# A change to a kernel

A Trainium2 kernel in Tile. Each change is traced through the code before it is run; then its result is given, and at the end why.

## The reference

~~~python
import numpy as np
import jax
import jax.numpy as jnp
def _softmax(x, axis=-1):
    return jax.nn.softmax(x, axis=axis)
def _gelu(x):
    return jax.nn.gelu(x, approximate=True)
def _silu(x):
    return jax.nn.silu(x)
def _sigmoid(x):
    return jax.nn.sigmoid(x)
def _layernorm(x, axis=-1, eps=1e-05):
    m = jnp.mean(x, axis=axis, keepdims=True)
    v = jnp.var(x, axis=axis, keepdims=True)
    return (x - m) / jnp.sqrt(v + eps)
def _scatter_add(tgt, idx, src, axis=0):
    return tgt.at[idx].add(src)
def _segment_sum(src, seg, n):
    return jax.ops.segment_sum(src, seg, n)
kernel_name = 'mk_gnn_ffn_d1_gnn_r8_933d51'
def setup_inputs(seed: int=0):
    np.random.seed(seed)
    _w = jnp.asarray
    def _rec_inputs():
        import jax
        import jax.numpy as jnp
        _gk = jax.random.key(seed)
        x = -8.776e-05 + 1 * jax.random.normal(jax.random.fold_in(_gk, 1), (1250, 512), jnp.float32)
        src = jax.random.randint(jax.random.fold_in(_gk, 2), (20000,), 0, 1250, jnp.int32)
        dst = jax.random.randint(jax.random.fold_in(_gk, 3), (20000,), 0, 1250, jnp.int32)
        _o = jnp.argsort(dst, stable=True)
        src = src[_o]
        dst = dst[_o]
        return (x, src, dst)
    x, src, dst = _rec_inputs()
    def _L0_gnn_setup():
        import jax, jax.numpy as jnp
        import numpy as np
        N_NODES = 1250
        N_EDGES = 20000
        D_IN = 512
        D_OUT = 512
        LEAKY_SLOPE = 0.01
        EPS = 1e-12
        key = jax.random.key(seed)
        k1, k2, k3, k4, k5, k6 = jax.random.split(key, 6)
        x = jax.random.normal(k1, (N_NODES, D_IN), dtype=jnp.float32)
        src = jax.random.randint(k2, (N_EDGES,), 0, N_NODES, dtype=jnp.int64)
        dst = jax.random.randint(k3, (N_EDGES,), 0, N_NODES, dtype=jnp.int64)
        scale = 1.0 / np.sqrt(D_IN)
        W_self = jax.random.normal(k4, (D_IN, D_OUT), dtype=jnp.float32) * scale
        W_neigh = jax.random.normal(k5, (D_IN, D_OUT), dtype=jnp.float32) * scale
        b = jax.random.normal(k6, (D_OUT,), dtype=jnp.float32) * scale
        return {'x': x, 'src': src, 'dst': dst, 'W_self': W_self, 'W_neigh': W_neigh, 'b': b}
    _L0_gnn_all = _L0_gnn_setup()
    _L0_gnn_in = {k: v for k, v in _L0_gnn_all.items() if k in ('W_self', 'W_neigh', 'b')}
    del _L0_gnn_all
    def _L0_ffn_setup():
        import jax, jax.numpy as jnp
        import numpy as np
        DIM = 512
        FFN_DIM = 1408
        GROUP = 128
        EPS = 1e-05
        def _quantize_weight(w, group_size):
            o, i = w.shape
            wg = w.reshape(o, i // group_size, group_size)
            scale = jnp.mean(jnp.abs(wg), axis=-1, keepdims=True) + EPS
            wq = jnp.clip(jnp.round(wg / scale), -1.0, 1.0) * scale
            return wq.reshape(o, i)
        def _bitlinear(x, w, group_size=GROUP):
            wq = w + jax.lax.stop_gradient(_quantize_weight(w, group_size) - w)
            return jnp.einsum('bsd,fd->bsf', x, wq)
        key = jax.random.key(seed)
        k_x, k_g, k_u, k_d = jax.random.split(key, 4)
        x = jax.random.normal(k_x, (8, 512, DIM), dtype=jnp.float32)
        sd_in = 1.0 / np.sqrt(DIM)
        sd_ffn = 1.0 / np.sqrt(FFN_DIM)
        w_gate = jax.random.normal(k_g, (FFN_DIM, DIM), dtype=jnp.float32) * sd_in
        w_up = jax.random.normal(k_u, (FFN_DIM, DIM), dtype=jnp.float32) * sd_in
        w_down = jax.random.normal(k_d, (DIM, FFN_DIM), dtype=jnp.float32) * sd_ffn
        return {'x': x, 'w_gate': w_gate, 'w_up': w_up, 'w_down': w_down}
    _L0_ffn_all = _L0_ffn_setup()
    _L0_ffn_in = {k: v for k, v in _L0_ffn_all.items() if k in ('w_gate', 'w_up', 'w_down')}
    del _L0_ffn_all
    return {'x': x, 'src': src, 'dst': dst, 'L0_gnn_W_self': _L0_gnn_in['W_self'], 'L0_gnn_W_neigh': _L0_gnn_in['W_neigh'], 'L0_gnn_b': _L0_gnn_in['b'], 'L0_ffn_w_gate': _L0_ffn_in['w_gate'], 'L0_ffn_w_up': _L0_ffn_in['w_up'], 'L0_ffn_w_down': _L0_ffn_in['w_down']}
def reference(x, src, dst, L0_gnn_W_self, L0_gnn_W_neigh, L0_gnn_b, L0_ffn_w_gate, L0_ffn_w_up, L0_ffn_w_down):
    import jax
    import jax.numpy as jnp
    def _L0_gnn_ref(x, src, dst, W_self, W_neigh, b):
        import jax, jax.numpy as jnp
        import numpy as np
        N_NODES = 1250
        N_EDGES = 20000
        D_IN = 512
        D_OUT = 512
        LEAKY_SLOPE = 0.01
        EPS = 1e-12
        msg_sum = jax.ops.segment_sum(x[src], dst, num_segments=N_NODES)
        deg = jax.ops.segment_sum(jnp.ones((src.shape[0],), x.dtype), dst, num_segments=N_NODES)
        neigh = msg_sum / jnp.maximum(deg, 1.0)[:, None]
        h = x @ W_self + neigh @ W_neigh + b
        h = jnp.where(h >= 0, h, LEAKY_SLOPE * h)
        norm = jnp.sqrt(jnp.sum(h * h, axis=1, keepdims=True))
        return h / jnp.maximum(norm, EPS)
    def _L0_ffn_ref(x, w_gate, w_up, w_down):
        import jax, jax.numpy as jnp
        import numpy as np
        DIM = 512
        FFN_DIM = 1408
        GROUP = 128
        EPS = 1e-05
        def _quantize_weight(w, group_size):
            o, i = w.shape
            wg = w.reshape(o, i // group_size, group_size)
            scale = jnp.mean(jnp.abs(wg), axis=-1, keepdims=True) + EPS
            wq = jnp.clip(jnp.round(wg / scale), -1.0, 1.0) * scale
            return wq.reshape(o, i)
        def _bitlinear(x, w, group_size=GROUP):
            wq = w + jax.lax.stop_gradient(_quantize_weight(w, group_size) - w)
            return jnp.einsum('bsd,fd->bsf', x, wq)
        gate = _bitlinear(x, w_gate)
        up = _bitlinear(x, w_up)
        h = jax.nn.silu(gate) * up
        return _bitlinear(h, w_down)
    x = x + _L0_gnn_ref(_layernorm(x, axis=-1), src, dst, L0_gnn_W_self, L0_gnn_W_neigh, L0_gnn_b)
    x = x + _L0_ffn_ref(_layernorm(x, axis=-1)[None], L0_ffn_w_gate, L0_ffn_w_up, L0_ffn_w_down)[0]
    return x
_drawn_inputs = setup_inputs
def setup_inputs(seed=0):
    import zlib
    import numpy as np
    out = dict(_drawn_inputs(seed))
    spreads = {}
    factors = {'L0_gnn_W_neigh': 5.211, 'L0_gnn_b': 8.0}
    for name, (base, spread) in spreads.items():
        noise = np.random.default_rng([zlib.crc32(name.encode()), seed]).standard_normal(out[name].shape)
        drawn = base * np.exp(spread * noise) if base else spread * noise
        out[name] = jnp.asarray(drawn.astype(out[name].dtype))
    for name, factor in factors.items():
        out[name] = (out[name] * factor).astype(out[name].dtype)
    return out
~~~

## The kernel

This version passes the check below.

~~~python
from contextlib import ExitStack
import concourse.bass as bass
import concourse.tile as tile
from concourse import mybir
from concourse._compat import with_exitstack
from concourse.masks import make_identity
F32 = mybir.dt.float32
F32R = mybir.dt.float32r
FP16 = mybir.dt.float16
BF16 = mybir.dt.bfloat16
I32 = mybir.dt.int32
AF = mybir.ActivationFunctionType
ALU = mybir.AluOpType
AX = mybir.AxisListType
PSUM = bass.MemoryType.PSUM
P = 128
N = 1250
E = 20000
D = 512
F = 1408
KC = D // P
FC = F // P
NT = (N + P - 1) // P
ROWS = [min(P, N - j * P) for j in range(NT)]
NG = NT // 2
RUN = [17] * (NT - 1) + [13]
EC = (E + P - 1) // P
EPAD = E + P * max(RUN)
NONE = 4096
XS = 1024.0
GBUF = 8
OC = 6
PRIO = 1500
BLOCKS = ((0, 4), (4, 8), (8, 11))
def merged(*streams):
    steps = []
    for n, (s, a, b) in enumerate(streams):
        total, at = sum(c for c, _ in s) or 1.0, 0.0
        for i, (c, f) in enumerate(s):
            steps.append((a + (b - a) * at / total, n, i, c, f))
            at += c
    return [(c, f) for _, _, _, c, f in sorted(steps, key=lambda t: t[:3])]
@with_exitstack
def gnn_ffn(ctx, tc, x, edges, dst_t, w_self, w_neigh, b, w_gate, w_up, w_down, out):
    nc = tc.nc
    V, S, T, G = nc.vector, nc.scalar, nc.tensor, nc.gpsimd
    one = ctx.enter_context(tc.tile_pool(name="one", bufs=1))
    dram = ctx.enter_context(tc.tile_pool(name="dram", bufs=1, space=bass.MemoryType.DRAM))
    w16 = ctx.enter_context(tc.tile_pool(name="w16", bufs=3))
    h4 = ctx.enter_context(tc.tile_pool(name="h4", bufs=8))
    t2 = ctx.enter_context(tc.tile_pool(name="t2", bufs=4))
    q1 = ctx.enter_context(tc.tile_pool(name="q1", bufs=2))
    gp = ctx.enter_context(tc.tile_pool(name="gp", bufs=GBUF))
    ohp = ctx.enter_context(tc.tile_pool(name="ohp", bufs=4))
    x1p = ctx.enter_context(tc.tile_pool(name="x1p", bufs=4))
    xtp = ctx.enter_context(tc.tile_pool(name="xtp", bufs=2))
    f1 = ctx.enter_context(tc.tile_pool(name="f1", bufs=4))
    sm = ctx.enter_context(tc.tile_pool(name="sm", bufs=4))
    ps = ctx.enter_context(tc.tile_pool(name="ps", bufs=8, space=PSUM))
    def t2k(tag="t2k"):
        return t2.tile([P, D], F32, name=tag, tag=tag, bufs=4)
    def raw2():
        return t2.tile([P, 2, D], F32, name="raw", tag="raw", bufs=3)
    def bank(shape, dt=F32, tag="mm"):
        bufs = {"mm": 2, "gate": 3, "agg": 2, "sm": 1}[tag]
        return ps.tile(shape, dt, name="bank_" + tag, tag=tag, bufs=bufs)
    LN_E = G
    LNS = ((0,), (1, 2, 3), tuple(range(4, NT)))
    SUMS = [V, S] * 6
    CMPS = [V] * FC
    TS = [G] * 3 + [V] * 8
    SCALES = [S, V] * 6
    D_SUM = V
    warm = one.tile([P, 1], F32, name="warm")
    V.memset(warm, 0.0)
    S.activation(warm, warm, AF.Silu)
    dst_i = f1.tile([P, EC], I32, name="dst_i", tag="a")
    identf = one.tile([P, P], F32, name="identf")
    make_identity(nc, identf)
    ident16 = one.tile([P, P], FP16, name="ident16")
    V.tensor_copy(ident16, identf)
    iota_i = f1.tile([P, P], I32, name="iota_i", tag="a")
    G.iota(iota_i, pattern=[[1, P]], base=0, channel_multiplier=0)
    iota16 = one.tile([P, P, OC], FP16, name="iota16")
    V.tensor_copy(iota16, iota_i[:, :, None].to_broadcast([P, P, OC]))
    run_i = one.tile([P, 2], I32, name="run_i")
    G.iota(run_i[:, 0:1], pattern=[[0, 1]], base=0, channel_multiplier=RUN[0])
    G.iota(run_i[:, 1:2], pattern=[[0, 1]], base=0, channel_multiplier=RUN[-1])
    run_f = one.tile([P, 2], F32, name="run_f")
    V.tensor_copy(run_f, run_i)
    ones_f = one.tile([P, P], F32, name="ones_f")
    V.memset(ones_f, 1.0)
    ones16 = one.tile([P, 1], FP16, name="ones16")
    V.memset(ones16, 1.0)
    bias_b = one.tile([P, D], F32, name="bias_b")
    def rsqrt(v, n, e=V):
        bufs = 4 if n <= 2 else 1
        r = sm.tile([P, n], F32, name="rs_r", tag=f"rs_r{n}", bufs=bufs)
        t = sm.tile([P, n], F32, name="rs_t", tag=f"rs_t{n}", bufs=bufs)
        u = sm.tile([P, n], F32, name="rs_u", tag=f"rs_u{n}", bufs=bufs)
        V.tensor_scalar(r.bitcast(I32), v.bitcast(I32), -0.5, float(0x5F3759DF), ALU.mult, ALU.add)
        e.tensor_tensor(t, r, r, ALU.mult)
        e.tensor_tensor(t, t, v, ALU.mult)
        e.tensor_scalar(u, t, 0.375, -1.25, ALU.mult, ALU.add)
        e.tensor_tensor(u, u, t, ALU.mult)
        if e is V:
            V.scalar_tensor_tensor(r, u, 1.875, r, ALU.add, ALU.mult)
        else:
            e.tensor_scalar(u, u, 1.875, None, ALU.add)
            e.tensor_tensor(r, u, r, ALU.mult)
        e.tensor_tensor(t, r, r, ALU.mult)
        e.tensor_tensor(t, t, v, ALU.mult)
        e.tensor_scalar(t, t, -0.5, 1.5, ALU.mult, ALU.add)
        e.tensor_tensor(r, r, t, ALU.mult)
        return r
    def stats(mv, xt):
        st = sm.tile([P, 6], F32, name="bn_st", tag="bn_st")
        V.bn_stats(st, xt)
        V.bn_aggr(mv, st)
    def split_r(dst_hi, dst_lo, src, lo_engine=None):
        S.activation(dst_hi, src, AF.Copy)
        (lo_engine or V).tensor_tensor(dst_lo, src, dst_hi.bitcast(F32), ALU.subtract)
    def load_x(j, tag):
        r = ROWS[j]
        pool = {"x1": x1p, "g": gp, "rl": t2}[tag]
        xt = pool.tile([P, D], F32, name=tag, tag=tag)
        if r < P:
            G.memset(xt, 0.0)
        nc.sync.dma_start(xt[:r], x[j * P:j * P + r, :])
        return xt
    deg = one.tile([P, NT], F32, name="deg")
    ed, dl = [], []
    def windows():
        dst_f = f1.tile([P, EC], F32, name="dst_f", tag="a")
        V.tensor_copy(dst_f, dst_i)
        below = one.tile([P, NT], F32, name="below")
        V.memset(below[:, 0:1], 0.0)
        junk = f1.tile([P, EC], F32, name="junk", tag="a")
        for j in range(1, NT):
            V.tensor_scalar(junk, dst_f, float(j * P), None, ALU.is_lt, ALU.add, accum_out=below[:, j:j + 1])
        start_ps = bank([P, NT])
        T.matmul(start_ps, ones_f, below, start=True, stop=True)
        start_i = one.tile([P, NT], I32, name="start_i")
        V.tensor_scalar(start_i[:, 0:NT - 1], start_ps[:, 0:NT - 1], run_f[:, 0:1], None, ALU.add)
        V.tensor_scalar(start_i[:, NT - 1:NT], start_ps[:, NT - 1:NT], run_f[:, 1:2], None, ALU.add)
        for j in range(NT):
            e = one.tile([P, RUN[j], 2], I32, name=f"ed{j}")
            G.indirect_dma_start(
                out=e.rearrange("p r c -> p (r c)"), out_offset=None, in_=edges,
                in_offset=bass.IndirectOffsetOnAxis(ap=start_i[:, j:j + 1], axis=0))
            ed.append(e)
    def local_dst(j):
        d_ = one.tile([P, RUN[j]], FP16, name=f"dl{j}")
        V.tensor_scalar(d_, ed[j][:, :, 1], float(-j * P), None, ALU.add)
        dl.append(d_)
    def load_gnn(w):
        raws = []
        for k in range(0, KC, 2):
            raw = raw2()
            nc.sync.dma_start(raw, w[k * P:(k + 2) * P, :].rearrange("(k p) d -> p k d", p=P))
            raws.append(raw)
        return raws
    wns = w16.tile([P, 2, KC, 2, D], FP16, name="wns", tag="w16")
    wsc = one.tile([P, 2], F32, name="wsc")
    wun = one.tile([P, 2], F32, name="wun")
    def split_gnn(i, raws, ex):
        ssq = sm.tile([P, 2], F32, name="ssq", tag="ssq")
        for h, raw in enumerate(raws):
            S.activation(wns[:, i, 2 * h:2 * h + 2, 0, :].bitcast(BF16), raw, AF.Square, accum_out=ssq[:, h:h + 1])
        f2 = bank([P, 1])
        for h in range(2):
            T.matmul(f2, ones_f, ssq[:, h:h + 1], start=(h == 0), stop=(h == 1))
        c, ic = wsc[:, i:i + 1], wun[:, i:i + 1]
        V.tensor_scalar(c.bitcast(I32), f2.bitcast(I32), -0.5, float(0x5F3759DF + (13 << 23)), ALU.mult, ALU.add)
        V.tensor_scalar(c.bitcast(I32), c.bitcast(I32), 0x7F800000, None, ALU.bitwise_and)
        V.tensor_scalar(ic.bitcast(I32), c.bitcast(I32), -1.0, float((254 + ex) << 23), ALU.mult, ALU.add)
        for h, raw in enumerate(raws):
            hi, lo = (wns[:, i, 2 * h:2 * h + 2, q, :] for q in range(2))
            S.activation(hi, raw, AF.Copy, scale=c)
            V.scalar_tensor_tensor(lo, raw, c, hi, ALU.mult, ALU.subtract)
        return [wns[:, i, k] for k in range(KC)]
    table = dram.tile([NT * P, 2 * D], FP16, name="table")
    base_d = dram.tile([NT * P, D], F32, name="base_d")
    def mm3(acc, xh, xl, wts, ks, last):
        for k in ks:
            T.matmul(acc, xh(k), wts[k][:, 0, :], start=(k == 0), stop=False)
        for k in ks:
            T.matmul(acc, xl(k), wts[k][:, 0, :], start=False, stop=False)
        for k in ks:
            T.matmul(acc, xh(k), wts[k][:, 1, :], start=False, stop=(k == last))
    def transpose4(src, tag):
        tp = bank([P, KC, P], tag=tag)
        for k in range(KC):
            T.transpose(tp[:, k, :], src[:, k * P:(k + 1) * P], identf)
        return tp
    xnt = {}
    def ln1(js, xts):
        n = len(js)
        mv = sm.tile([P, n, 2], F32, name="l_mv", tag=f"l_mv{n}", bufs=1)
        v = sm.tile([P, n], F32, name="l_v", tag=f"l_v{n}", bufs=1)
        for i in range(n):
            stats(mv[:, i, :], xts[i])
        V.tensor_scalar(v, mv[:, :, 1], 1e-5, None, ALU.add)
        rs = rsqrt(v, n, LN_E)
        LN_E.tensor_scalar(rs, rs, XS, None, ALU.mult)
        for i, j in enumerate(js):
            xn = t2k()
            V.tensor_scalar(xn, xts[i], mv[:, i, 0:1], rs[:, i:i + 1], ALU.subtract, ALU.mult)
            yield j, xn
    def xn_t(j, xn):
        tp = transpose4(xn, "agg")
        if j % 2 == 0:
            pair = h4.tile([P, 2, 2, KC, P], FP16, name="xh", tag="h4")
            xnt[j], xnt[j + 1] = pair[:, 0], pair[:, 1]
        xh = xnt[j]
        S.activation(xh[:, 0], tp, AF.Copy)
        V.tensor_tensor(xh[:, 1], tp, xh[:, 0], ALU.subtract)
    def product(j, wts):
        xh = xnt[j]
        y = bank([P, D], tag="gate")
        mm3(y, lambda k: xh[:, 0, k, :], lambda k: xh[:, 1, k, :], wts, range(KC), KC - 1)
        return y
    def neigh_part(j, wts):
        y = product(j, wts)
        yt = t2.tile([P, 2 * D], FP16, name="yt", tag="rl")
        a = S.activation(yt[:, 0:D], y, AF.Copy, scale=2.0 ** -12)
        v = V.scalar_tensor_tensor(yt[:, D:2 * D], y, 2.0 ** -12, yt[:, 0:D], ALU.mult, ALU.subtract)
        nc.sync.dma_start(table[j * P:(j + 1) * P, :], yt)
        return a.ins, v.ins
    kept = {}
    def self_part(j, wts):
        acc = product(j, wts)
        bt = t2k("rl" if j < 2 else "t2k")
        V.scalar_tensor_tensor(bt, acc, wun[:, 1:2], bias_b, ALU.mult, ALU.add)
        nc.sync.dma_start(base_d[j * P:(j + 1) * P, :], bt)
        kept[j] = bt
    wgt = one.tile([P, KC, F], FP16, name="wgt")
    wut = one.tile([P, 6, F], FP16, name="wut")
    s_all = one.tile([P, FC, 4, 2], F32, name="s_all")
    th_all = one.tile([P, FC, 8], F32, name="th_all")
    sg = one.tile([P, FC, KC], F32, name="sg")
    su = one.tile([P, FC, 2], F32, name="su")
    rf = one.tile([P, FC, 6], FP16, name="rf")
    rs_all = one.tile([P, FC, 6], F32, name="rs_all")
    wdt = []
    raws = {}
    junk16 = one.tile([P, P], BF16, name="junk16")
    def group_sums(raw, n, s, engine):
        if engine is S:
            for g in range(n):
                S.activation(junk16, raw[:, g], AF.Abs, accum_out=s[:, g:g + 1])
        else:
            V.tensor_reduce(s, raw, AX.X, ALU.add, apply_absolute_value=True)
    def grouped(raw):
        return raw.rearrange("p w (g i) -> p (w g) i", i=P)
    def sums(f, engine):
        group_sums(grouped(raws[f]), 2 * KC, s_all[:, f].rearrange("p a b -> p (a b)"), engine)
    def scales(f0, f1_):
        n = f1_ - f0
        s, th = s_all[:, f0:f1_], th_all[:, f0:f1_]
        sf = s.rearrange("p f a b -> p (f a b)")
        V.tensor_scalar(sf, sf, 1.0 / P, 1e-5, ALU.mult, ALU.add)
        V.tensor_scalar(th.rearrange("p f k -> p (f k)"), sf, 0.5, None, ALU.mult)
        ra = sm.tile([P, FC, 2], F32, name="q_ra", tag="q_ra", bufs=2)[:, 0:n]
        V.reciprocal(ra, s[:, :, 2:4, 0])
        V.tensor_scalar(sg[:, f0:f1_].rearrange("p f (a b) -> p f a b", b=2), s[:, :, 0:2], 1.0 / XS, None, ALU.mult)
        r = sm.tile([P, FC, 2], F32, name="q_r", tag="q_r", bufs=2)[:, 0:n]
        e = sm.tile([P, FC, 2], F32, name="q_e", tag="q_e", bufs=2)[:, 0:n]
        V.tensor_tensor(r, s[:, :, 2:4, 1], ra, ALU.mult)
        V.tensor_scalar(e, r, 1.0, None, ALU.max)
        V.tensor_scalar(e.bitcast(I32), e.bitcast(I32), 0x7F800000, None, ALU.bitwise_and)
        V.scalar_tensor_tensor(su[:, f0:f1_], e, 1.0 / (XS * XS), s[:, :, 2:4, 0], ALU.mult, ALU.mult)
        c = rs_all[:, f0:f1_, 0:4:2]
        q = rs_all[:, f0:f1_, 1:4:2]
        V.tensor_scalar(c.bitcast(I32), e.bitcast(I32), -1.0, float(264 << 23), ALU.mult, ALU.add)
        V.tensor_tensor(r, r, c, ALU.mult)
        V.tensor_copy(rf[:, f0:f1_, 0:4:2], c)
        V.tensor_copy(rf[:, f0:f1_, 1:4:2], r)
        V.tensor_copy(q, rf[:, f0:f1_, 1:4:2])
        V.tensor_tensor(rs_all[:, f0:f1_, 4:6], r, q, ALU.subtract)
        V.tensor_copy(rf[:, f0:f1_, 4:6], rs_all[:, f0:f1_, 4:6])
    def codes(raw, n, th, cmp_engine=V, t_engine=V):
        t = q1.tile([P, 2 * KC, P], FP16, name="q_t", tag="q_t")[:, 0:n]
        c = q1.tile([P, 2 * KC, P], FP16, name="q_c", tag="q_c")[:, 0:n]
        S.activation(t, raw, AF.Sign)
        S.activation(raw, raw, AF.Abs)
        cmp_engine.tensor_tensor(c, raw, th.to_broadcast([P, n, P]), ALU.is_gt)
        t_engine.tensor_tensor(t, t, c, ALU.mult)
        return t
    def prep_gate_up(f, cmp_engine=V, t_engine=V, scale_engine=V):
        fs = slice(f * P, (f + 1) * P)
        t = codes(grouped(raws.pop(f)), 2 * KC, th_all[:, f, :, None], cmp_engine, t_engine)
        nc.sync.dma_start(wgt[:, :, fs], t[:, 0:KC], transpose=True)
        w = q1.tile([P, 6, P], FP16, name="q_w", tag="q_w")
        if scale_engine is S:
            for i in range(6):
                S.activation(w[:, i], t[:, KC + (i if i < 4 else 2 * i - 7)], AF.Copy, scale=rs_all[:, f, i:i + 1])
        else:
            V.tensor_tensor(w[:, 0:4], t[:, KC:], rf[:, f, 0:4, None].to_broadcast([P, 4, P]), ALU.mult)
            V.tensor_tensor(w[:, 4:6], t[:, KC + 1::2], rf[:, f, 4:6, None].to_broadcast([P, 2, P]), ALU.mult)
        nc.sync.dma_start(wut[:, :, fs], w, transpose=True)
    DC = [(0, 4), (4, 4), (8, 3)]
    def prep_down(c, o2):
        f0, n = DC[c]
        rt = raw2()
        raw = rt.rearrange("p o d -> p (o d)")[:, 0:2 * n * P]
        nc.sync.dma_start(raw.rearrange("p (o d) -> p o d", o=2),
                          w_down[2 * o2 * P:(2 * o2 + 2) * P, f0 * P:(f0 + n) * P].rearrange("(o p) d -> p o d", p=P))
        raw = raw.rearrange("p (g i) -> p g i", i=P)
        s = sm.tile([P, 2 * KC], F32, name="q_s", tag="q_s")[:, 0:2 * n]
        th = sm.tile([P, 2 * KC], F32, name="q_th", tag="q_th")[:, 0:2 * n]
        group_sums(raw, 2 * n, s, D_SUM)
        V.tensor_scalar(s, s, 1.0 / P, 1e-5, ALU.mult, ALU.add)
        V.tensor_scalar(th, s, 0.5, None, ALU.mult)
        t = codes(raw, 2 * n, th[:, :, None])
        for g in range(2 * n):
            S.activation(raw[:, g], t[:, g], AF.Copy, scale=s[:, g:g + 1])
        if o2 == 0:
            wt = w16.tile([P, KC, 2, D], F32R, name="wt", tag="w16")
            wdt.extend(wt[:, k] for k in range(n))
            wds.append(wt)
        for i in range(2):
            o = 2 * o2 + i
            tp = bank([P, n, P])
            for g in range(n):
                T.transpose(tp[:, g, :], raw[:, i * n + g, :], identf)
            os_ = slice(o * P, (o + 1) * P)
            split_r(wds[c][:, 0:n, 0, os_], wds[c][:, 0:n, 1, os_], tp)
    wds = []
    def onehot(dcols, n):
        oh = ohp.tile([P, P, OC], FP16, name="oh", tag="oh")
        V.tensor_tensor(oh[:, :, 0:n], iota16[:, :, 0:n], dcols[:, None, :].to_broadcast([P, P, n]), ALU.is_equal)
        return oh
    def gather(idx):
        g = gp.tile([P, 2 * D], FP16, name="g", tag="g")
        G.indirect_dma_start(out=g, out_offset=None, in_=table[:, :],
                             in_offset=bass.IndirectOffsetOnAxis(ap=idx, axis=0))
        return g
    chunks = [(j, c) for j in range(NT) for c in range(RUN[j])]
    gs, ohs = {}, {}
    accs = {}
    def need_gather(n):
        while len(gs) <= min(n, len(chunks) - 1):
            j, c = chunks[len(gs)]
            gs[(j, c)] = gather(ed[j][:, c, 0:1])
    def need_onehot(n):
        while len(ohs) <= min(n, len(chunks) - 1):
            j, c = chunks[len(ohs)]
            m = min(OC, RUN[j] - c)
            if c == 0:
                local_dst(j)
            oh = onehot(dl[j][:, c:c + m], m)
            for i in range(m):
                ohs[(j, c + i)] = oh[:, :, i]
    def agg_chunk(n):
        j, c = chunks[n]
        if c == 0:
            accs[j] = (bank([P, D], tag="agg"), bank([P, 1], tag="sm"))
        acc, dg = accs[j]
        need_gather(n + GBUF - 2)
        need_onehot(n)
        g, oh = gs[(j, c)], ohs[(j, c)]
        last = c == RUN[j] - 1
        T.matmul(acc, oh, g[:, 0:D], start=(c == 0), stop=False)
        T.matmul(acc, oh, g[:, D:2 * D], start=False, stop=last)
        T.matmul(dg, oh, ones16, start=(c == 0), stop=last)
        if last:
            V.tensor_copy(deg[:, j:j + 1], dg)
    def node_loads(j):
        bt = t2k("rl")
        nc.sync.dma_start(bt, base_d[j * P:(j + 1) * P, :])
        return bt, load_x(j, "rl")
    def node_h(j, acc, degree, bt, ss):
        rd = sm.tile([P, 1], F32, name="rd", tag="rd")
        V.tensor_scalar(rd, degree, 1.0, None, ALU.max)
        V.reciprocal(rd, rd)
        V.tensor_scalar(rd, rd, wun[:, 0:1], None, ALU.mult)
        h = t2k()
        V.scalar_tensor_tensor(h, acc, rd, bt, ALU.mult, ALU.add)
        V.scalar_tensor_tensor(h, h, 0.01, h, ALU.mult, ALU.max)
        S.activation(bt, h, AF.Square, accum_out=ss)
        return h
    def node_a(hs, xrs, ss):
        n = len(hs)
        V.tensor_scalar(ss, ss, 1e-24, None, ALU.max)
        rn = rsqrt(ss, n)
        mv = sm.tile([P, n, 2], F32, name="n_mv", tag=f"n_mv{n}")
        x1s, xns = [], []
        for i in range(n):
            x1 = x1p.tile([P, D], F32, name="x1", tag="x1")
            V.scalar_tensor_tensor(x1, hs[i], rn[:, i:i + 1], xrs[i], ALU.mult, ALU.add)
            stats(mv[:, i, :], x1)
            x1s.append(x1)
        v = sm.tile([P, n], F32, name="n_v", tag=f"n_v{n}")
        V.tensor_scalar(v, mv[:, :, 1], 1e-5, None, ALU.add)
        rs = rsqrt(v, n)
        V.tensor_scalar(rs, rs, XS, None, ALU.mult)
        for i in range(n):
            xn = t2k()
            V.tensor_scalar(xn, x1s[i], mv[:, i, 0:1], rs[:, i:i + 1], ALU.subtract, ALU.mult)
            xns.append(xn)
        return x1s, xns
    def node_b(xn, xt_g, half, dma):
        sl = slice(half * P, (half + 1) * P)
        if dma:
            xl = q1.tile([P, 2, D], FP16, name="xl", tag="xl")
            S.activation(xl[:, 0], xn, AF.Copy)
            V.tensor_tensor(xl[:, 1], xn, xl[:, 0], ALU.subtract)
            nc.sync.dma_start(xt_g.rearrange("p i k n -> p (i k) n")[:, :, sl], xl.rearrange("p i d -> p (i d)"),
                              transpose=True)
        else:
            tp = transpose4(xn, "agg")
            S.activation(xt_g[:, 0, :, sl], tp, AF.Copy)
            V.tensor_tensor(xt_g[:, 1, :, sl], tp, xt_g[:, 0, :, sl], ALU.subtract)
    def ffn_steps(g, xt_g, x1s):
        n = P + ROWS[2 * g + 1]
        hs, pend = [], []
        def finish():
            f, pu, sl = pend.pop()
            u = f1.tile([P, 2 * P], F32, name="u", tag="u", bufs=2)[:, 0:n]
            S.activation(u, pu[:, 0], AF.Copy, scale=su[:, f, 0:1])
            V.scalar_tensor_tensor(u, pu[:, 1], su[:, f, 1:2], u, ALU.mult, ALU.add)
            hh = sl
            V.tensor_tensor(hh, u, sl, ALU.mult)
            if f % 2 == 0:
                hs.append(h4.tile([P, 2, 2, 2 * P], F32R, name="hp", tag="h4"))
            hp = hs[-1]
            S.activation(hp[:, 0, f % 2, 0:n], hh, AF.Copy)
            return hp[:, 1, f % 2, 0:n], hh, hp[:, 0, f % 2, 0:n].bitcast(F32)
        def chunk(f):
            fs = slice(f * P, (f + 1) * P)
            pg = [bank([P, 2, 2 * P], tag="gate") for _ in range(2)]
            for k in range(KC):
                o = pg[k // 2][:, k % 2, 0:n]
                T.matmul(o, wgt[:, k, fs], xt_g[:, 0, k, 0:n], start=True, stop=False)
                T.matmul(o, wgt[:, k, fs], xt_g[:, 1, k, 0:n], start=False, stop=True)
            a = f1.tile([P, 2 * P], F32, name="a", tag="a")[:, 0:n]
            S.activation(a, pg[0][:, 0, 0:n], AF.Copy, scale=sg[:, f, 0:1])
            lo = finish() if pend else None
            for k in range(1, KC):
                V.scalar_tensor_tensor(a, pg[k // 2][:, k % 2, 0:n], sg[:, f, k:k + 1], a, ALU.mult, ALU.add)
            if lo:
                V.tensor_tensor(*lo, ALU.subtract)
            sl = a
            S.activation(sl, a, AF.Silu)
            pu = bank([P, 2, 2 * P], tag="mm")[:, :, 0:n]
            for h in range(2):
                o, ka, kb = pu[:, h], 2 * h, 2 * h + 1
                T.matmul(o, wut[:, ka, fs], xt_g[:, 0, ka, 0:n], start=True, stop=False)
                T.matmul(o, wut[:, ka, fs], xt_g[:, 1, ka, 0:n], start=False, stop=False)
                T.matmul(o, wut[:, kb, fs], xt_g[:, 0, kb, 0:n], start=False, stop=False)
                T.matmul(o, wut[:, kb, fs], xt_g[:, 1, kb, 0:n], start=False, stop=False)
                T.matmul(o, wut[:, 4 + h, fs], xt_g[:, 0, kb, 0:n], start=False, stop=True)
            pend.append((f, pu, sl))
            if f == FC - 1:
                V.tensor_tensor(*finish(), ALU.subtract)
        dacc = {}
        def down(i, ks):
            j = 2 * g + i
            r = ROWS[j]
            if ks[0] == 0:
                dacc[i] = bank([P, D], tag="mm")[0:r]
            ts = slice(i * P, i * P + r)
            mm3(dacc[i], lambda k: hs[k // 2][:, 0, k % 2, ts], lambda k: hs[k // 2][:, 1, k % 2, ts], wdt, ks, FC - 1)
            if ks[-1] == FC - 1:
                ot = t2k()
                V.tensor_tensor(ot[0:r], dacc[i], x1s[i][0:r], ALU.add)
                nc.sync.dma_start(out[j * P:j * P + r, :], ot[0:r])
        steps = [(2.14, lambda f=f: chunk(f)) for f in range(FC)]
        for i in range(2):
            for ks in ((0, 1, 2), (3, 4, 5), (6, 7, 8), (9, 10)):
                steps.append((0.64 * len(ks), lambda i=i, ks=ks: down(i, ks)))
        return steps
    def run(steps):
        for _, f in steps:
            f()
    xin = [load_x(0, "x1")]
    wn_raw = load_gnn(w_neigh)
    xin += [load_x(j, "x1") for j in range(1, 4)]
    xin += [load_x(j, "g") for j in range(4, NT)]
    nc.sync.dma_start(dst_i, dst_t)
    early = [w16.tile([P, 4, 2, D], F32, name="early", tag="w16") for _ in range(2)]
    ws_raw = []
    def load_early(q):
        fs = slice(q * 4 * P, (q + 1) * 4 * P)
        for i, w in enumerate((w_gate, w_up)):
            nc.sync.dma_start(early[q][:, :, i, :], w[fs, :].rearrange("(f p) d -> p f d", p=P))
        for f in range(4):
            raws[4 * q + f] = early[q][:, f]
    load_early(0)
    with tc.high_priority():
        ready = [r for js in LNS[:2] for r in ln1(js, [xin[j] for j in js])]
    wn = split_gnn(0, wn_raw, 2)
    lns = ln1(LNS[2], [xin[j] for j in LNS[2]])
    xn_t(*ready[0])
    ydone = []
    for j in range(NT):
        if j + 1 < NT:
            xn_t(*ready[j + 1])
        ydone.append(neigh_part(j, wn))
        if j + 4 < NT:
            ready.append(next(lns))
        if j == 1:
            windows()
            ws_raw.extend(load_gnn(w_self))
            nc.sync.dma_start(bias_b, b.to_broadcast([P, D]))
        if j == 2:
            load_early(1)
    ws = split_gnn(1, ws_raw, -10)
    def sums_of(f):
        if f >= 8:
            raw = raw2()
            fs = slice(f * P, (f + 1) * P)
            nc.sync.dma_start(raw[:, 0, :], w_gate[fs, :])
            nc.sync.dma_start(raw[:, 1, :], w_up[fs, :])
            raws[f] = raw
        sums(f, SUMS[f])
    prep = []
    for a_, b_ in BLOCKS:
        prep += [(0.5, lambda f=f: sums_of(f)) for f in range(a_, b_)]
        prep.append((0.5, lambda a_=a_, b_=b_: scales(a_, b_)))
        prep += [(1.0, lambda f=f: prep_gate_up(f, CMPS[f], TS[f], SCALES[f])) for f in range(a_, b_)]
    downs = [(0.5, lambda c=c, o=o: prep_down(c, o)) for c in range(3) for o in range(KC // 2)]
    selfs = [(2.6, lambda j=j: self_part(j, ws)) for j in range(NT)]
    xts, x1s, loads, hv, ss = {}, {}, {}, {}, {}
    def node_1(j):
        g, i = divmod(j, 2)
        if i == 0:
            ss[g] = sm.tile([P, 2], F32, name="ss", tag="ss")
        with tc.high_priority(PRIO):
            node_chain(j, g, i)
    def node_chain(j, g, i):
        hv[j] = node_h(j, accs[j][0], deg[:, j:j + 1], loads[j][0], ss[g][:, i:i + 1])
        if g == 0:
            q, xns = node_a([hv[j]], [loads[j][1]], ss[g][:, i:i + 1])
            x1s[g] = x1s.get(g, []) + q
            if i == 0:
                xts[g] = xtp.tile([P, 2, KC, 2 * P], FP16, name="xt_g", tag="xt_g")
            node_b(xns[0], xts[g], i, False)
        elif i:
            x1s[g], xns = node_a([hv[j - 1], hv[j]], [loads[j - 1][1], loads[j][1]], ss[g])
            xts[g] = xtp.tile([P, 2, KC, 2 * P], FP16, name="xt_g", tag="xt_g")
            for q in range(2):
                node_b(xns[q], xts[g], q, True)
    def agg_steps(js):
        steps = []
        for j in js:
            n0 = chunks.index((j, 0))
            for c in range(RUN[j]):
                def f(j=j, c=c, n=n0 + c):
                    if c == 4:
                        loads[j] = (kept[j], xin[j]) if j < 2 else node_loads(j)
                    agg_chunk(n)
                steps.append((0.45, f))
            steps.append((0.0, lambda j=j: node_1(j)))
        return steps
    run(merged((selfs, 0.0, 1.0), (prep, 0.0, 1.0), (agg_steps((0, 1)), 0.0, 0.8)))
    for g in range(NG):
        steps = ffn_steps(g, xts[g], x1s[g])
        if g == 0:
            steps = merged((steps[:FC], 0.0, 1.0), (downs, 0.0, 1.0)) + steps[FC:]
        run(merged((steps, 0.0, 1.0), (agg_steps((2 * g + 2, 2 * g + 3)) if g + 1 < NG else [], 0.0, 0.65)))
    tot = one.tile([P, 1], F32, name="tot")
    V.tensor_reduce(tot, deg, AX.X, ALU.add)
    tot_ps = bank([1, 1], tag="sm")
    T.matmul(tot_ps, tot, ones_f[:, 0:1], start=True, stop=True)
    bad = one.tile([1, 1], I32, name="bad")
    V.tensor_scalar(bad, tot_ps, float(E), None, ALU.not_equal)
    rv = nc.values_load(bad[0:1, 0:1], min_val=0, max_val=1)
    with tc.If(rv):
        for g in range(NG):
            xt_g = xtp.tile([P, 2, KC, 2 * P], FP16, name="xt_g", tag="xt_g")
            for i in range(2):
                j = 2 * g + i
                acc = t2k()
                dg = one.tile([P, 1], F32, name="slow_deg")
                V.memset(acc, 0.0)
                V.memset(dg, 0.0)
                with tc.For_i(0, EC, 1) as c:
                    e = sm.tile([P, 2], I32, name="slow_e", tag="slow_e")
                    nc.sync.dma_start(e, edges[bass.ds(c * P, P), :])
                    d_ = sm.tile([P, 1], FP16, name="slow_d", tag="slow_d")
                    V.tensor_scalar(d_, e[:, 1:2], float(-j * P), None, ALU.add)
                    gt = gather(e[:, 0:1])
                    oh = onehot(d_, 1)[:, :, 0]
                    pa = bank([P, D], tag="agg")
                    T.matmul(pa, oh, gt[:, 0:D], start=True, stop=False)
                    T.matmul(pa, oh, gt[:, D:2 * D], start=False, stop=True)
                    pd = bank([P, 1], tag="sm")
                    T.matmul(pd, oh, ones16, start=True, stop=True)
                    V.tensor_tensor(acc, pa, acc, ALU.add)
                    V.tensor_tensor(dg, pd, dg, ALU.add)
                if i == 0:
                    ssg = sm.tile([P, 2], F32, name="ss", tag="ss")
                bt, xr = node_loads(j)
                hv[i] = (node_h(j, acc, dg, bt, ssg[:, i:i + 1]), xr)
            xs, xns = node_a([hv[0][0], hv[1][0]], [hv[0][1], hv[1][1]], ssg)
            for i in range(2):
                node_b(xns[i], xt_g, i, False)
            run(ffn_steps(g, xt_g, xs))
_ORDER = ["x", "edges", "dst_t", "L0_gnn_W_self", "L0_gnn_W_neigh", "L0_gnn_b",
          "L0_ffn_w_gate", "L0_ffn_w_up", "L0_ffn_w_down"]
def layout(inputs):
    import numpy as np
    a = {k: np.ascontiguousarray(v) for k, v in inputs.items()}
    src, dst = a.pop("src"), a.pop("dst")
    edges = np.empty((EPAD, 2), np.int32)
    edges[:E, 0] = src
    edges[:E, 1] = dst
    edges[E:, 0] = 0
    edges[E:, 1] = NONE
    a["edges"] = edges
    dst_t = np.full((P * EC,), NONE, np.int32)
    dst_t[:E] = dst
    a["dst_t"] = dst_t.reshape(P, EC)
    a["L0_gnn_b"] = a["L0_gnn_b"].reshape(1, D)
    return {k: a[k] for k in _ORDER}
def kernel(**inputs):
    import concourse.bacc as bacc
    from concourse.bass_utils import run_bass_kernel_spmd
    arrays = {f"in_{k}_dram": v for k, v in layout(inputs).items()}
    nc = bacc.Bacc("TRN2", target_bir_lowering=False, num_devices=1)
    args = [nc.dram_tensor(k, v.shape, mybir.dt.from_np(v.dtype), kind="ExternalInput").ap()
            for k, v in arrays.items()]
    args.append(nc.dram_tensor("out_0_dram", (N, D), F32, kind="ExternalOutput").ap())
    with tile.TileContext(nc, schedule_with_timeline_sim=True) as tc:
        gnn_ffn(tc, *args)
    r = run_bass_kernel_spmd(nc, [arrays], core_ids=[0])
    return r.results[0]["out_0_dram"]
TLS = True
~~~

## The check

Each version is built for the chip and then run in the instruction-level simulator with its race detector on. The run must end, and the outputs must be finite and agree with the reference within bounds. A version can fail by a data race, a semaphore race, a deadlock, NaN or inf, wrong values, a read of memory that it has not written, or a refusal by the build. The simulator fills memory that was never written with NaN and refuses most reads of bytes that still belong to an earlier tile. Tile gives a tile its slot at its first write; tiles of one tag take their slots in the order in which the code first writes them, while other ready work may be reordered; a deadlock over slots is found when the kernel is built.

## Change 1, to the kernel above

~~~diff
--- before.py
+++ after.py
@@ -64,9 +64,10 @@
     def bank(shape, dt=F32, tag="mm"):
         bufs = {"mm": 2, "gate": 3, "agg": 2, "sm": 1}[tag]
         return ps.tile(shape, dt, name="bank_" + tag, tag=tag, bufs=bufs)
-    LN_E = G
-    LNS = ((0,), (1, 2, 3), tuple(range(4, NT)))
-    SUMS = [V, S] * 6
+    LN_ES = (V, V, G, G, G)
+    LNS = ((0,), (1,), (2, 3), (4, 5, 6), (7, 8, 9))
+    SUMS = [S, S, S, S] + [V, S] * 4
+    CW = 4
     CMPS = [V] * FC
     TS = [G] * 3 + [V] * 8
     SCALES = [S, V] * 6
@@ -93,25 +94,31 @@
     ones16 = one.tile([P, 1], FP16, name="ones16")
     V.memset(ones16, 1.0)
     bias_b = one.tile([P, D], F32, name="bias_b")
-    def rsqrt(v, n, e=V):
-        bufs = 4 if n <= 2 else 1
+    def rsqrt(v, n, e=V, scale=1.0):
+        bufs = 4 if n <= 2 else 2
         r = sm.tile([P, n], F32, name="rs_r", tag=f"rs_r{n}", bufs=bufs)
         t = sm.tile([P, n], F32, name="rs_t", tag=f"rs_t{n}", bufs=bufs)
         u = sm.tile([P, n], F32, name="rs_u", tag=f"rs_u{n}", bufs=bufs)
+        def square_v(o, q):
+            if n == 1 and e is V:
+                V.scalar_tensor_tensor(o, q, v, q, ALU.mult, ALU.mult)
+            else:
+                e.tensor_tensor(o, q, q, ALU.mult)
+                e.tensor_tensor(o, o, v, ALU.mult)
+        def shifted(o, q, c, m):
+            if e is V:
+                V.scalar_tensor_tensor(o, q, c, m, ALU.add, ALU.mult)
+            else:
+                w = q if o is m else o
+                e.tensor_scalar(w, q, c, None, ALU.add)
+                e.tensor_tensor(o, w, m, ALU.mult)
         V.tensor_scalar(r.bitcast(I32), v.bitcast(I32), -0.5, float(0x5F3759DF), ALU.mult, ALU.add)
-        e.tensor_tensor(t, r, r, ALU.mult)
-        e.tensor_tensor(t, t, v, ALU.mult)
-        e.tensor_scalar(u, t, 0.375, -1.25, ALU.mult, ALU.add)
-        e.tensor_tensor(u, u, t, ALU.mult)
-        if e is V:
-            V.scalar_tensor_tensor(r, u, 1.875, r, ALU.add, ALU.mult)
-        else:
-            e.tensor_scalar(u, u, 1.875, None, ALU.add)
-            e.tensor_tensor(r, u, r, ALU.mult)
-        e.tensor_tensor(t, r, r, ALU.mult)
-        e.tensor_tensor(t, t, v, ALU.mult)
-        e.tensor_scalar(t, t, -0.5, 1.5, ALU.mult, ALU.add)
-        e.tensor_tensor(r, r, t, ALU.mult)
+        square_v(t, r)
+        shifted(u, t, -10.0 / 3, t)
+        shifted(r, u, 5.0, r)
+        square_v(t, r)
+        e.tensor_scalar(u, t, -0.5 * 0.375 ** 3 * scale, 1.5 * 0.375 * scale, ALU.mult, ALU.add)
+        e.tensor_tensor(r, r, u, ALU.mult)
         return r
     def stats(mv, xt):
         st = sm.tile([P, 6], F32, name="bn_st", tag="bn_st")
@@ -194,15 +201,14 @@
             T.transpose(tp[:, k, :], src[:, k * P:(k + 1) * P], identf)
         return tp
     xnt = {}
-    def ln1(js, xts):
+    def ln1(js, xts, e=V):
         n = len(js)
-        mv = sm.tile([P, n, 2], F32, name="l_mv", tag=f"l_mv{n}", bufs=1)
-        v = sm.tile([P, n], F32, name="l_v", tag=f"l_v{n}", bufs=1)
+        mv = sm.tile([P, n, 2], F32, name="l_mv", tag=f"l_mv{n}", bufs=2)
+        v = sm.tile([P, n], F32, name="l_v", tag=f"l_v{n}", bufs=2)
         for i in range(n):
             stats(mv[:, i, :], xts[i])
         V.tensor_scalar(v, mv[:, :, 1], 1e-5, None, ALU.add)
-        rs = rsqrt(v, n, LN_E)
-        LN_E.tensor_scalar(rs, rs, XS, None, ALU.mult)
+        rs = rsqrt(v, n, e, XS)
         for i, j in enumerate(js):
             xn = t2k()
             V.tensor_scalar(xn, xts[i], mv[:, i, 0:1], rs[:, i:i + 1], ALU.subtract, ALU.mult)
@@ -284,7 +290,9 @@
         c = q1.tile([P, 2 * KC, P], FP16, name="q_c", tag="q_c")[:, 0:n]
         S.activation(t, raw, AF.Sign)
         S.activation(raw, raw, AF.Abs)
-        cmp_engine.tensor_tensor(c, raw, th.to_broadcast([P, n, P]), ALU.is_gt)
+        for h in ((0, n),) if CW >= n else ((0, CW), (CW, n)):
+            q = slice(*h)
+            cmp_engine.tensor_tensor(c[:, q], raw[:, q], th[:, q].to_broadcast([P, h[1] - h[0], P]), ALU.is_gt)
         t_engine.tensor_tensor(t, t, c, ALU.mult)
         return t
     def prep_gate_up(f, cmp_engine=V, t_engine=V, scale_engine=V):
@@ -393,8 +401,7 @@
             x1s.append(x1)
         v = sm.tile([P, n], F32, name="n_v", tag=f"n_v{n}")
         V.tensor_scalar(v, mv[:, :, 1], 1e-5, None, ALU.add)
-        rs = rsqrt(v, n)
-        V.tensor_scalar(rs, rs, XS, None, ALU.mult)
+        rs = rsqrt(v, n, V, XS)
         for i in range(n):
             xn = t2k()
             V.tensor_scalar(xn, x1s[i], mv[:, i, 0:1], rs[:, i:i + 1], ALU.subtract, ALU.mult)
@@ -489,16 +496,17 @@
             raws[4 * q + f] = early[q][:, f]
     load_early(0)
     with tc.high_priority():
-        ready = [r for js in LNS[:2] for r in ln1(js, [xin[j] for j in js])]
+        ready = [r for js, e in zip(LNS[:1], LN_ES) for r in ln1(js, [xin[j] for j in js], e)]
     wn = split_gnn(0, wn_raw, 2)
-    lns = ln1(LNS[2], [xin[j] for j in LNS[2]])
+    lns = (r for js, e in zip(LNS[1:], LN_ES[1:]) for r in ln1(js, [xin[j] for j in js], e))
     xn_t(*ready[0])
+    ready += [next(lns) for _ in range(2)]
     ydone = []
     for j in range(NT):
         if j + 1 < NT:
             xn_t(*ready[j + 1])
         ydone.append(neigh_part(j, wn))
-        if j + 4 < NT:
+        if j + 3 < NT:
             ready.append(next(lns))
         if j == 1:
             windows()
@@ -536,7 +544,7 @@
             x1s[g] = x1s.get(g, []) + q
             if i == 0:
                 xts[g] = xtp.tile([P, 2, KC, 2 * P], FP16, name="xt_g", tag="xt_g")
-            node_b(xns[0], xts[g], i, False)
+            node_b(xns[0], xts[g], i, True)
         elif i:
             x1s[g], xns = node_a([hv[j - 1], hv[j]], [loads[j - 1][1], loads[j][1]], ss[g])
             xts[g] = xtp.tile([P, 2, KC, 2 * P], FP16, name="xt_g", tag="xt_g")
~~~

### Trace

1. The hunks in order.
 - Constants: `LN_E` becomes `LN_ES`, `LNS` has five groups, `SUMS` is `[S]*4 + [V,S]*4`, and `CW = 4` is new.
 - `rsqrt`: rescaled polynomial, a `scale` argument, helpers `square_v` and `shifted`, tags `rs_*3` with two slots.
 - `ln1`: an engine argument, two slots for `l_mv{n}` and `l_v{n}`, XS folded in.
 - `codes`: the compare is split along the group axis.
 - `node_a`: XS folded in.
 - Main: `ready` starts with one entry, `lns` chains the groups, two `next` calls, and the guard is `j + 3 < NT`.
 - `node_chain`, g == 0: `node_b(..., True)`, so tag `xl` and a DMA transpose into `xt_g`.

2. Constants. `LN_E` was read only in `ln1`, which now uses `e`. `SUMS` has 4 + 8 = 12 entries for f = 0..10. For f = 0..3, eight `S.activation(junk16, raw[:, g], AF.Abs, accum_out=s[:, g:g + 1])` write s_all[:, f] columns 0..7 in full, so `scales(0, 4)` finds all 32 columns written. S already took the odd f with the same dtypes.

3. Does the rescaled rsqrt give the same number? Let t = r0²v. The old first step was r0(0.375t² − 1.25t + 1.875). The new one is u = (t − 10/3)t, r = (u + 5)r0, which is r0(t² − 10t/3 + 5), the old value divided by 0.375. Then t' = t1/0.375². The last factor is scale·0.375·(1.5 − 0.5·0.375²·t') = scale·0.375·(1.5 − 0.5·t1), and the product with r1/0.375 is scale·r1(1.5 − 0.5·t1). It equals the old result times scale. The call on `ss` keeps scale 1.0; the two LayerNorm calls pass XS and drop the separate multiply. At ss = 1e-24, r is about 2.7e12 and r² about 7e24, far from fp32 overflow.

4. Do the helpers overwrite a value still needed?
 - `shifted(u, t, -10.0/3, t)` on G: o is u and m is t, so w = u; u = t + c, then u = u·t, and t survives.
 - `shifted(r, u, 5.0, r)`: o is m, so w = u; u = u + 5, r = u·r, and r is read intact.
 - On V both are `scalar_tensor_tensor` with an immediate, the second in place element for element as in the old line.
 - `square_v` with n = 1 on V computes (q·v)·q with v a [P,1] fp32 pointer scalar. Its callers pass `l_v1`, `n_v1` or `ss[g][:, i:i+1]`, all [P,1]. All inputs start at partition 0, so the Trainium skill's hang for Vector inputs in different quadrants does not arise.
 - `u` is wholly rewritten before the last product.
 G touches only SBUF here. Its chain stays in each core's own partitions, so the stale read across Q7 cores of which the Trainium skill warns has no place.

5. Does the generator chain supply every xn? LNS[0] gives ready[0]. Zipped from index 1: (1,) on V, (2,3) on G, (4,5,6) on G, (7,8,9) on G, nine tiles. Two `next` calls give ready[1] and ready[2]. Trip j=0 uses ready[1] and appends 3; j=1 uses ready[2] and appends 4; j=6 uses ready[7] and appends 9; j=7 appends none; j=8 uses ready[9]. The calls total 2 + 7 = 9, so there is neither StopIteration nor a missing index.

6. Can slots deadlock? `t2k` has four slots and indices 0..3 fill them. Index 4 is first written at j=1 and needs xn0 released, whose transposes are traced before the loop. Index 9, at j=6, needs xn5, transposed at j=4. Tag `rs_r3` sees two groups in two slots; `l_mv1` holds tiles 0 and 1; `rs_r1` and `rs_r2` rotate four with readers traced before any reuse. The gp tag `g` holds xin[4..9]; their last reader is traced at j=6, before the first table gather is traced. xin[2] and xin[3] are last read by j=0, before x1 asks for its slots. No cycle forms.

7. Space. Per-partition bytes: w16 49152, h4 32768, t2 28672, q1 15360, gp 16384, ohp 6144, x1p 8192, xtp 8192, f1 6144, together 171008. `one` with 32-byte rounding is about 37376, and `sm` before about 3296: 211680. The Trainium skill gives about 208 KiB usable, 212992. In `sm`, `rs_*6` (96) goes and `rs_*3` grows by 96; `l_mv` goes from 128 to 192, `l_v` from 96 to 192. The net is +160, reaching 211840, with about 1150 bytes left. `xl` existed already, so the g == 0 use adds nothing.

8. Compare split. n is 8 in `prep_gate_up` and 8, 8, 6 in `prep_down`. Slices are (0,4),(4,8) or (0,4),(4,6). `th` is [P,n,1] in both callers, so `th[:, q]` is [P,4,1] or [P,2,1] and broadcasts to the matching width. Together the slices write all of `c[:, 0:n]` before `t_engine.tensor_tensor(t, t, c, ALU.mult)`; the reader on G is ordered by Tile through the tile's access history.

9. Does the g == 0 transpose cover `xt_g`? For j=0 `sl` is 0:128, and for j=1 it is 128:256. Each DMA sends `xl` [128, 1024] fp16 to an output [128, 8, 128], block i·4+k, matching `p (i k) n`; row = feature within the block, column = node. That is the layout `transpose4` plus the hi/lo split gave, with hi and lo computed from xn before the transpose, so the values are equal. Dtype is two bytes, 128 partitions, and the slice offset is 256 bytes, meeting the skill's alignment of 32.

10. Can the new transposes corrupt others? The weight transposes into `wgt` and `wut` run in the same period, and the skill warns of two transposing streams. Every transpose is issued by `nc.sync`, one stream, so the condition fails. `xl` has two slots: j=0 and j=1 take both, and group 1 waits for j=0's DMA, traced earlier. FFN matmuls of group 0 read `xt_g` after both halves, with completion semaphores from Tile. PSUM `agg` loses two transposing users, which only loosens it.

11. Weighing: the algebra closes exactly, the index counts meet, and the space fits by about 1.1 KiB. The riskiest new access is the DMA write of group 0's `xt_g` among weight transposes; `nc.sync.dma_start(... transpose=True)` on the single queue, with both `sl` halves covered, closes it. The forecast is that the version passes, with remaining doubt in the narrow space margin.

Verdict before the run: it passes the check (chance of passing: 91 in 100).

### Result

The version passed the check.

## Why change 1 passed

A near version gave wrong values:

~~~text
output 0 (1250, 512): relative error 6.291e-02 (under 2e-2 is asked for); farthest at (394, 211): 0.04691775515675545 for 0.39501050114631653
~~~

From that version to this one:

~~~diff
--- before.py
+++ after.py
@@ -110,6 +110,7 @@
                 V.scalar_tensor_tensor(o, q, c, m, ALU.add, ALU.mult)
             else:
-                e.tensor_scalar(o, q, c, None, ALU.add)
-                e.tensor_tensor(o, o, m, ALU.mult)
+                w = q if o is m else o
+                e.tensor_scalar(w, q, c, None, ALU.add)
+                e.tensor_tensor(o, w, m, ALU.mult)
         V.tensor_scalar(r.bitcast(I32), v.bitcast(I32), -0.5, float(0x5F3759DF), ALU.mult, ALU.add)
         square_v(t, r)
~~~

The riskiest place is `shifted` on the engine branch that is not `V`. `shifted(r, u, 5.0, r)` passes one tile as both output and multiplier, and must give (u + 5)·r0. `w = q if o is m else o` puts the sum into `u`, so `e.tensor_tensor(o, w, m, ALU.mult)` still reads the old `r`. For `shifted(u, t, -10.0 / 3, t)`, `o` is not `m`, so the sum goes into `u` and `t` survives.

The near version wrote the sum into `o`. There `r` became u + 5 and was then multiplied by itself, giving (u + 5)². For v = 1 and r0 about 1, u + 5 is 8/3: the correct intermediate is about 2.67, the near version's about 7.1, and the final factor about −5.5 instead of 1 (by hand, not run).

`LN_ES = (V, V, G, G, G)` sends tiles 2 to 9 through this branch; tiles 0 and 1 use V's fused form. The worst row, 394, is in tile 3, in the G group `(2, 3)`, which fits; neighbour sums also carry the error between rows. The values stayed finite, so the message is a relative error of 6.291e-02. The deciding rule, not overwriting an operand still to be read, comes from the code. A simulator pass settles nothing about the chip.

The trace in hindsight. The forecast was right. Step 4 decided it: it ran both `shifted` calls on G and found "u = u + 5, r = u·r, and r is read intact", exactly what the near version lacked. Step 3's algebra completes it: the last factor is scale·0.375·(1.5 − 0.5·t1), so the product is scale·r1(1.5 − 0.5·t1).

Recounted: seven appends plus two `next` calls cover nine tiles, and the space total is 211840 bytes against about 208 KiB, leaving about 1 KiB. The pass settles the doubt over that margin for this build. It shows no simulator fault from the extra transposes in group 0; chip behaviour was not run.

To carry over. When in-place arithmetic moves into a helper that splits a fused operation in two, run each call whose output is also an input and check that the intermediate does not overwrite it, on every engine branch that the callers select.
